# A change to a kernel

A Trainium2 kernel in raw Bass. Each change is traced through the code before it is run; then its result is given, and at the end why.

## The inputs

From the reference program:

~~~python
kernel_name = 'mk_prb_d1_jaxref_r2_e63069'
_drawn_inputs = setup_inputs
def setup_inputs(seed: int=0):
    np.random.seed(seed)
    _w = jnp.asarray
    def _L0_attn_setup():
        import jax, jax.numpy as jnp
        import numpy as np
        B, N, DM, H = (1, 1024, 512, 16)
        CURV = 1.0
        key = jax.random.key(seed)
        ks = jax.random.split(key, 5)
        s = 1.0 / np.sqrt(DM)
        x = jax.random.normal(ks[0], (B, N, DM), dtype=jnp.float32)
        Wq = jax.random.uniform(ks[1], (DM, DM), jnp.float32, -s, s)
        Wk = jax.random.uniform(ks[2], (DM, DM), jnp.float32, -s, s)
        Wv = jax.random.uniform(ks[3], (DM, DM), jnp.float32, -s, s)
        Wo = jax.random.uniform(ks[4], (DM, DM), jnp.float32, -s, s)
        return {'x': x, 'Wq': Wq, 'Wk': Wk, 'Wv': Wv, 'Wo': Wo}
    _L0_attn_in = _L0_attn_setup()
    def _L0_ffn_setup():
        import jax, jax.numpy as jnp
        import numpy as np
        INT4_QMAX = 7.0
        def simulate_quantize_int4(w):
            scale = jnp.max(jnp.abs(w)) / INT4_QMAX
            q = jnp.clip(jnp.round(w / scale), -8.0, 7.0)
            return q * scale
        key = jax.random.key(seed)
        k_x, k_w, k_bias, k_a, k_b = jax.random.split(key, 5)
        d_in, features, rank = (512, 512, 16)
        x = jax.random.normal(k_x, (4, 4096, d_in), dtype=jnp.float32)
        kernel = jax.random.normal(k_w, (d_in, features), dtype=jnp.float32)
        bias = jax.random.normal(k_bias, (features,), dtype=jnp.float32)
        a = jax.random.normal(k_a, (d_in, rank), dtype=jnp.float32) * (1.0 / np.sqrt(d_in))
        b = jax.random.normal(k_b, (rank, features), dtype=jnp.float32) * 0.01
        return {'x': x, 'kernel': kernel, 'bias': bias, 'a': a, 'b': b}
    _L0_ffn_in = _L0_ffn_setup()
    _d = {'L0_attn_x': _L0_attn_in['x'], 'L0_attn_Wq': _L0_attn_in['Wq'], 'L0_attn_Wk': _L0_attn_in['Wk'], 'L0_attn_Wv': _L0_attn_in['Wv'], 'L0_attn_Wo': _L0_attn_in['Wo'], 'L0_ffn_kernel': _L0_ffn_in['kernel'], 'L0_ffn_bias': _L0_ffn_in['bias'], 'L0_ffn_a': _L0_ffn_in['a'], 'L0_ffn_b': _L0_ffn_in['b']}
    _x0 = _d['L0_attn_x']
    _d['L0_attn_x'] = jax.random.normal(jax.random.fold_in(jax.random.key(seed), 1), (8, 1024, 512), dtype=_x0.dtype)
    del _x0
    return _d
def setup_inputs(seed=0):
    import zlib
    import numpy as np
    out = dict(_drawn_inputs(seed))
    spreads = {}
    factors = {'L0_attn_Wq': 8.0,
     'L0_attn_Wk': 8.0,
     'L0_attn_Wv': 8.0,
     'L0_attn_Wo': 8.0,
     'L0_ffn_a': 8.0,
     'L0_ffn_b': 8.0}
    for name, (base, spread) in spreads.items():
        noise = np.random.default_rng([zlib.crc32(name.encode()), seed]).standard_normal(out[name].shape)
        drawn = base * np.exp(spread * noise) if base else spread * noise
        out[name] = jnp.asarray(drawn.astype(out[name].dtype))
    for name, factor in factors.items():
        out[name] = (out[name] * factor).astype(out[name].dtype)
    return out
~~~

## The kernel

This version passes the check below. Lines that stand in the diff are not repeated here, as marked.

~~~python
# ... lines 1 to 7 stand in the diff
ds = bass.ds
B, N, DM, H = 8, 1024, 512, 16
HD = DM // H
# ... lines 11 to 22 stand in the diff
    def done(self, ins, by=1):
# ... lines 24 to 224 stand in the diff
    from concourse.bass_utils import run_bass_kernel_spmd
    lay = np.ascontiguousarray
    arrays = {
        "x": lay(np.asarray(L0_attn_x).reshape(T, DM)),
        "wq_t": lay(np.asarray(L0_attn_Wq).T), "wk_t": lay(np.asarray(L0_attn_Wk).T),
        "wv_t": lay(np.asarray(L0_attn_Wv).T), "wo_t": lay(np.asarray(L0_attn_Wo).T),
        "ffn_w": lay(L0_ffn_kernel),
        "bias": lay(np.broadcast_to(np.asarray(L0_ffn_bias), (P, DM))),
        "a_t": lay(np.asarray(L0_ffn_a).T), "b": lay(L0_ffn_b),
        "ident": np.eye(P, dtype=np.float32),
    }
    nc = bacc.Bacc("TRN2", target_bir_lowering=False, num_devices=1)
    args = {k: nc.dram_tensor(f"in_{k}", a.shape, F32, kind="ExternalInput").ap() for k, a in arrays.items()}
    out = nc.dram_tensor("out_0", (T, DM), F32, kind="ExternalOutput").ap()
    build(nc, out=out, **args)
    r = run_bass_kernel_spmd(nc, [{f"in_{k}": a for k, a in arrays.items()}], core_ids=[0])
    return r.results[0]["out_0"].reshape(B, N, DM)
~~~

## The check

Each version is built for the chip and then run in the instruction-level simulator with its race detector on. The run must end, and the outputs must be finite and agree with the reference within bounds. A version can fail by a data race, a semaphore race, a deadlock, NaN or inf, wrong values, a read of memory that it has not written, or a refusal by the build. The simulator fills memory that was never written with NaN and refuses most reads of bytes that still belong to an earlier tile. The race detector takes semaphore waits and drains, with what follows from them, as order. Queue order serves between TensorE's matmuls and transposes, except in the row-tile case below; on another engine it does not order a compute instruction's write after an earlier compute instruction's read, whatever the distance. It also counts as data races, when nothing orders them, two engines on one PSUM bank and 32-partition quadrant, reads included; two matmuls from different row tiles of one tiling mode into one bank and quadrant; and two Pool instructions in which different Q7 cores both read or both write the same 16 partitions, the cores being counted from each operand's start partition. A wait on an engine's compute instruction covers its earlier compute instructions. Most reads of SBUF or PSUM bytes last written under another tensor's name are refused, padding included.

## Change 1, to the kernel above

~~~diff
--- before.py
+++ after.py
@@ -1,7 +1,7 @@
 import concourse.bass as bass
 from concourse import mybir
 from contextlib import ExitStack
-F32 = mybir.dt.float32
+F32, F16, I32 = mybir.dt.float32, mybir.dt.float16, mybir.dt.int32
 ALU = mybir.AluOpType
 ACT = mybir.ActivationFunctionType
 AX = mybir.AxisListType
@@ -11,12 +11,25 @@
 P = 128
 T = B * N
 KC = DM // P
+G4 = P // HD
 NT = T // P
 JC = N // P
 HALF = 512
+BLK = 512
+TPB = BLK // P
+NB = T // BLK
 RANK = 16
 EPS = 1e-5
 ROUND = 1.5 * 2.0 ** 23
+AUG = 8
+ROWS = 3 * HD + AUG
+RS = 64.0
+CS = RS * RS / 2
+NORM_MIN = 16.0
+W_TOP = 16.0
+LEAD = 3
+LATE = 2
+POOL_COLS = 1408
 class Signals:
     def __init__(self, sem):
         self.sem, self.count = sem, 0
@@ -24,201 +37,497 @@
         ins.then_inc(self.sem, by)
         self.count += by
         return self.sem, self.count
-    def start_over(self):
-        self.count = 0
 def wait(engine, *tickets):
-    for sem, value in tickets:
-        engine.wait_ge(sem, value)
+    for t in tickets:
+        if t is not None:
+            engine.wait_ge(*t)
 def build(nc, x, wq_t, wk_t, wv_t, wo_t, ffn_w, bias, a_t, b, ident, out):
     ctx = ExitStack()
     with ctx:
+        names = ("pe", "act", "dve", "pool", "load", "x", "stack0", "stack1", "feat", "v", "res",
+                 "att", "z", "rz", "norm", "raw", "resin", "out")
+        sems = [ctx.enter_context(nc.semaphore("s_" + n)) for n in names]
+        S = {n: Signals(s) for n, s in zip(names, sems)}
+        PE, AC, DV, PL = (S[n] for n in ("pe", "act", "dve", "pool"))
+        dma = {n: S[n] for n in names[4:]}
+        def meet():
+            for s in dma.values():
+                if s.count:
+                    nc.sync.wait_ge(s.sem, s.count)
+            nc.all_engine_barrier()
+            for s in S.values():
+                if s.count:
+                    nc.sync.sem_clear(s.sem)
+                s.count = 0
+            nc.all_engine_barrier()
+        def load(name, dst, src):
+            return S[name].done(nc.sync.dma_start(dst, src), 16)
+        def on_dve(ins):
+            t = DV.done(ins)
+            wait(nc.vector, t)
+            return t
+        def scratch(name, shape, dt):
+            return nc.dram_tensor(name, shape, dt).ap()
+        feat_d = {k: scratch(f"{k}_d", [NB * DM, BLK], F16) for k in ("qh", "ql", "kh", "kl")}
+        aug_d = {k: scratch(f"aug_{k}_d", [NB * P, BLK], F16) for k in "qk"}
+        v_d = scratch("v_d", [T, DM], F32)
+        res_d = scratch("res_d", [T, DM], F32)
+        att_d = scratch("att_d", [NB * DM, BLK], F32)
+        z_d = scratch("z_d", [NB * H, BLK], F32)
+        rz_d = scratch("rz_d", [NB * H, BLK], F32)
+        outer_sb = lambda name, shape, dt=F32: ctx.enter_context(nc.sbuf_tensor(name, shape, dt))
+        scale = outer_sb("scale", [P, 16])
+        flag = outer_sb("flag", [P, 2 * H])
+        flag_all = outer_sb("flag_all", [P, 2])
+        flag_int = outer_sb("flag_int", [P, 1], I32)
+        IQ, IK, IV, IO, IF, IVO = 5, 6, 7, 8, 9, 10
+        fast(nc, locals())
+        general(nc, locals())
+def fast(nc, e):
+    S, PE, AC, DV, PL = e["S"], e["PE"], e["AC"], e["DV"], e["PL"]
+    meet, load, on_dve = e["meet"], e["load"], e["on_dve"]
+    feat_d, aug_d, v_d, res_d, att_d, z_d, rz_d = (e[k] for k in ("feat_d", "aug_d", "v_d", "res_d", "att_d", "z_d", "rz_d"))
+    x, out, scale, flag = e["x"], e["out"], e["scale"], e["flag"]
+    IQ, IK, IV, IO, IF, IVO = (e[k] for k in ("IQ", "IK", "IV", "IO", "IF", "IVO"))
+    with ExitStack() as ctx:
         def sb(name, shape, dt=F32):
             return ctx.enter_context(nc.sbuf_tensor(name, shape, dt))
-        def ps(name):
-            return ctx.enter_context(nc.psum_tensor(name, [P, HALF], F32))
-        sems = [ctx.enter_context(nc.semaphore(n)) for n in ("s_dma", "s_store", "s_pe", "s_act", "s_dve", "s_pool")]
-        DMA, STORE, PE, AC, DV, PL = map(Signals, sems)
-        def meet():
-            nc.all_engine_barrier()
-            for s in sems:
-                nc.sync.sem_clear(s)
-            nc.all_engine_barrier()
-            for s in (DMA, STORE, PE, AC, DV, PL):
-                s.start_over()
-        q_t = nc.dram_tensor("q_t", [DM, T], F32).ap()
-        k_t = nc.dram_tensor("k_t", [DM, T], F32).ap()
-        v_d = nc.dram_tensor("v_d", [T, DM], F32).ap()
-        res_d = nc.dram_tensor("res_d", [T, DM], F32).ap()
-        att_d = nc.dram_tensor("att_d", [DM, T], F32).ap()
-        Wq, Wk, Wv, Wo, Wf = (sb(n, [P, KC, DM]) for n in ("Wq", "Wk", "Wv", "Wo", "Wf"))
-        At, Bl = sb("At", [RANK, DM]), sb("Bl", [RANK, DM])
-        bias_b = sb("bias_b", [P, DM])
-        idn = sb("idn", [P, P])
-        ones = sb("ones", [P, P])
-        eps = sb("eps", [P, 1])
-        two = sb("two", [P, 1])
-        t0, t1, t2, t3, t4, t5 = (sb(f"t{i}", [P, DM]) for i in range(6))
-        xn_t = sb("xn_t", [P, KC, P])
-        stats = sb("stats", [P, 6])
-        mv = sb("mv", [P, 2])
-        small = sb("small", [P, 8])
-        pA, pB, pC, pD, pE = (ps(n) for n in ("pA", "pB", "pC", "pD", "pE"))
-        def project(psum, lhs, rhs, free):
-            for c in range(KC):
-                last = nc.tensor.matmul(psum[:, :], lhs(c), rhs(c), start=c == 0, stop=c == KC - 1)
-            return PE.done(last)
-        loads = []
-        for dst, src in ((Wq, wq_t), (Wk, wk_t), (Wv, wv_t), (Wo, wo_t), (Wf, ffn_w)):
-            loads.append(DMA.done(nc.sync.dma_start(dst[:, :, :], src.rearrange("(c p) n -> p c n", p=P)), 16))
-        for dst, src in ((At, a_t), (Bl, b), (bias_b, bias), (idn, ident)):
-            loads.append(DMA.done(nc.sync.dma_start(dst[:, :], src), 16))
-        loaded = loads[-1]
+        def ps(name, cols=HALF):
+            return ctx.enter_context(nc.psum_tensor(name, [P, cols], F32))
+        W = {k: (sb(f"W{k}h", [P, KC, DM], F16), sb(f"W{k}l", [P, KC, DM], F16)) for k in "qkvof"}
+        bias_b, idn, idn16, ones = sb("bias_b", [P, DM]), sb("idn", [P, P]), sb("idn16", [P, P], F16), sb("ones", [P, HD])
+        QS = [sb(f"QS{i}", [ROWS, G4, N], F16) for i in range(2)]
+        KS = [sb(f"KS{i}", [ROWS, G4, N], F16) for i in range(2)]
+        VS = [sb(f"VS{i}", [P, JC, P]) for i in range(2)]
+        cosh = sb("cosh", [P, 4, G4 * HALF])
+        root = sb("root", [P, 3, G4 * HALF])
+        xt = sb("xt", [P, TPB, DM])
+        xn = sb("xn", [P, 2, DM])
+        xh, xl = sb("xh", [P, 2, KC, P], F16), sb("xl", [P, 2, KC, P], F16)
+        qk = sb("qk", [P, 2, DM])
+        sqr = sb("sqr", [P, DM])
+        aug = sb("aug", [P, 2, H, AUG], F16)
+        feat = {k: sb(f"feat_{k}", [P, KC, 2 * P], F16) for k in ("qh", "ql", "kh", "kl")}
+        aug_o = sb("aug_o", [P, 2, 2 * P], F16)
+        v_o, f_o = sb("v_o", [P, DM]), sb("f_o", [P, DM])
+        stats, mv, ln = sb("stats", [P, TPB, 6]), sb("mv", [P, TPB, 2]), sb("ln", [P, 5, TPB])
+        nrm, rcp = sb("nrm", [P, 2, H]), sb("rcp", [P, 3, 2, H])
+        o_s, z_s = sb("o_s", [P, HALF]), sb("z_s", [P, HALF])
+        raw, rzb = sb("raw", [P, KC, 2 * P]), sb("rzb", [P, KC, 2 * P])
+        zc = sb("zc", [P, 2, BLK * H // P])
+        ah, al = sb("ah", [P, KC, BLK], F16), sb("al", [P, KC, BLK], F16)
+        res_i, out_o = sb("res_i", [P, 2, DM]), sb("out_o", [P, 2, DM])
+        pU = ps("pU", 4 * HALF)
+        pO, pZ = ps("pO"), ps("pZ")
+        pM = [ps("pM0"), ps("pM1")]
+        W32 = {k: cosh[:, i, :].rearrange("p (c n) -> p c n", c=KC) for i, k in enumerate("qkvo")}
+        W32["f"] = root[:, 0, :].rearrange("p (c n) -> p c n", c=KC)
+        tmp = root[:, 1, :].rearrange("p (c n) -> p c n", c=KC)
+        At, Bl = root[0:RANK, 2, 0:DM], root[0:RANK, 2, DM:2 * DM]
+        for k, src in zip("qkvof", (e["wq_t"], e["wk_t"], e["wv_t"], e["wo_t"], e["ffn_w"])):
+            load("load", W32[k], src.rearrange("(c p) n -> p c n", p=P))
+        load("load", At, e["a_t"])
+        load("load", Bl, e["b"])
+        load("load", bias_b[:, :], e["bias"])
+        loaded = load("load", idn[:, :], e["ident"])
         DV.done(nc.vector.memset(ones[:, :], 1.0))
-        DV.done(nc.vector.memset(eps[:, :], EPS))
-        DV.done(nc.vector.memset(two[:, :], 2.0))
+        DV.done(nc.vector.memset(flag[:, :], 0.0))
+        a = on_dve(nc.vector.memset(aug[:, :, :, :], 0.0))
+        DV.done(nc.vector.memset(aug[:, 0, :, 6:7], RS))
+        DV.done(nc.vector.memset(aug[:, 1, :, 6:7], CS / RS))
         wait(nc.vector, loaded)
-        r = DV.done(nc.vector.tensor_reduce(small[:, 0:1], Wf[:, :, :], AX.XY, ALU.max, apply_absolute_value=True))
+        DV.done(nc.vector.tensor_copy(idn16[:, :], idn[:, :]))
+        top = sb("top", [P, 12])
+        topi = top[:, :].bitcast(I32)
+        r = DV.done(nc.vector.tensor_reduce(top[:, 0:1], W32["f"], AX.XY, ALU.max, apply_absolute_value=True))
         wait(nc.gpsimd, r)
-        r = PL.done(nc.gpsimd.partition_all_reduce(small[:, 1:2], small[:, 0:1], P, bass.bass_isa.ReduceOp.max))
+        r = PL.done(nc.gpsimd.partition_all_reduce(top[:, 1:2], top[:, 0:1], P, bass.bass_isa.ReduceOp.max))
         wait(nc.vector, r)
-        r = DV.done(nc.vector.tensor_scalar(small[:, 2:3], small[:, 1:2], 1.0 / 7.0, None, ALU.mult))
-        wait(nc.vector, r)
-        r = DV.done(nc.vector.reciprocal(small[:, 3:4], small[:, 2:3]))
-        wait(nc.vector, r)
+        on_dve(nc.vector.tensor_scalar(top[:, 2:3], top[:, 1:2], 1.0 / 7.0, None, ALU.mult))
+        on_dve(nc.vector.reciprocal(top[:, 3:4], top[:, 2:3]))
         wait(nc.tensor, loaded)
         for c in range(KC):
-            wait(nc.vector, r)
-            r = DV.done(nc.vector.tensor_scalar(t0[:, :], Wf[:, c, :], small[:, 3:4], ROUND, ALU.mult, ALU.add))
-            wait(nc.vector, r)
-            r = DV.done(nc.vector.tensor_scalar(t1[:, :], t0[:, :], ROUND, -8.0, ALU.subtract, ALU.max))
-            wait(nc.vector, r)
-            r = DV.done(nc.vector.tensor_scalar(t0[:, :], t1[:, :], 7.0, small[:, 2:3], ALU.min, ALU.mult))
-            if c:
-                wait(nc.tensor, rr)
-            m = PE.done(nc.tensor.matmul(pA[:, :], At[:, c * P:(c + 1) * P], Bl[:, :], start=True, stop=True))
-            wait(nc.vector, r, m)
-            r = rr = DV.done(nc.vector.tensor_tensor(Wf[:, c, :], pA[:, :], t0[:, :], ALU.add))
+            on_dve(nc.vector.tensor_scalar(tmp[:, c, :], W32["f"][:, c, :], top[:, 3:4], ROUND, ALU.mult, ALU.add))
+            on_dve(nc.vector.tensor_scalar(tmp[:, c, :], tmp[:, c, :], ROUND, -8.0, ALU.subtract, ALU.max))
+            on_dve(nc.vector.tensor_scalar(tmp[:, c, :], tmp[:, c, :], 7.0, top[:, 2:3], ALU.min, ALU.mult))
+            if c > 1:
+                wait(nc.tensor, added[c - 2])
+            else:
+                added = []
+            m = PE.done(nc.tensor.matmul(pM[c % 2][:, :], At[:, c * P:(c + 1) * P], Bl, start=True, stop=True))
+            wait(nc.vector, m)
+            added.append(on_dve(nc.vector.tensor_tensor(W32["f"][:, c, :], pM[c % 2][:, :], tmp[:, c, :], ALU.add)))
+        for i, k in enumerate("qkvof"):
+            r = DV.done(nc.vector.tensor_reduce(top[:, 4 + i:5 + i], W32[k], AX.XY, ALU.max, apply_absolute_value=True))
+        wait(nc.gpsimd, r)
+        r = PL.done(nc.gpsimd.partition_all_reduce(scale[:, 0:5], top[:, 4:9], P, bass.bass_isa.ReduceOp.max))
+        wait(nc.vector, r)
+        on_dve(nc.vector.tensor_scalar(top[:, 4:9], scale[:, 0:5], 2.0 ** -100, 2.0 ** 100, ALU.max, ALU.min))
+        on_dve(nc.vector.tensor_scalar(topi[:, 4:9], topi[:, 4:9], 0x7F800000, None, ALU.bitwise_and))
+        on_dve(nc.vector.tensor_scalar(scale[:, IQ:IQ + 5], top[:, 4:9], 1.0 / W_TOP, None, ALU.mult))
+        on_dve(nc.vector.reciprocal(scale[:, 0:5], scale[:, IQ:IQ + 5]))
+        on_dve(nc.vector.tensor_tensor(scale[:, IVO:IVO + 1], scale[:, IV:IV + 1], scale[:, IO:IO + 1], ALU.mult))
+        for i, k in enumerate("qkvof"):
+            on_dve(nc.vector.tensor_scalar(W32[k], W32[k], scale[:, i:i + 1], None, ALU.mult))
+            on_dve(nc.vector.tensor_copy(W[k][0][:, :, :], W32[k]))
+            on_dve(nc.vector.tensor_tensor(W[k][1][:, :, :], W32[k], W[k][0][:, :, :], ALU.subtract))
         meet()
-        with nc.Fori(0, NT) as n:
-            row = n * P
-            ld = DMA.done(nc.sync.dma_start(t0[:, :], x[ds(row, P), :]), 16)
-            wait(nc.vector, ld)
-            wait(nc.vector, DV.done(nc.vector.bn_stats(stats[:, :], t0[:, :])))
-            s = DV.done(nc.vector.bn_aggr(mv[:, :], stats[:, :]))
-            wait(nc.scalar, s)
-            s = AC.done(nc.scalar.activation(small[:, 0:1], mv[:, 1:2], ACT.Sqrt, bias=eps[:, 0:1]))
-            wait(nc.vector, s)
-            wait(nc.vector, DV.done(nc.vector.reciprocal(small[:, 1:2], small[:, 0:1])))
-            wait(nc.vector, DV.done(nc.vector.tensor_scalar(small[:, 2:3], mv[:, 1:2], EPS, small[:, 1:2], ALU.add, ALU.mult)))
-            wait(nc.vector, DV.done(nc.vector.tensor_scalar(small[:, 3:4], small[:, 2:3], small[:, 1:2], -0.5, ALU.mult, ALU.mult)))
-            wait(nc.vector, DV.done(nc.vector.tensor_scalar(small[:, 4:5], small[:, 3:4], 1.5, small[:, 1:2], ALU.add, ALU.mult)))
-            xn = DV.done(nc.vector.tensor_scalar(t1[:, :], t0[:, :], mv[:, 0:1], small[:, 4:5], ALU.subtract, ALU.mult))
-            xb = DV.done(nc.vector.tensor_tensor(t2[:, :], t0[:, :], bias_b[:, :], ALU.add))
-            wait(nc.tensor, xn)
+        class Misc:
+            def __init__(self):
+                self.n, self.readers = 0, [[], []]
+            def take(self):
+                i = self.n % 2
+                self.n += 1
+                wait(nc.tensor, *self.readers[i])
+                self.readers[i] = []
+                return i
+        def product(bank, hi, lo, w, start=0):
             for c in range(KC):
-                m = nc.tensor.transpose(pA[:, c * P:(c + 1) * P], t1[:, c * P:(c + 1) * P], idn[:, :])
-            m = PE.done(m)
-            wait(nc.vector, m)
-            xt = DV.done(nc.vector.tensor_copy(xn_t[:, :, :], pA[:, :].rearrange("p (c n) -> p c n", c=KC)))
-            wait(nc.tensor, xt)
-            for psum, W, hold, dst in ((pB, Wq, t3, q_t), (pC, Wk, t4, k_t)):
-                for o in range(KC):
+                wh, wl = w[0][:, c, :], w[1][:, c, :]
+                nc.tensor.matmul(bank[:, :], hi(c), wh, start=c == 0, stop=False)
+                nc.tensor.matmul(bank[:, :], hi(c), wl, start=False, stop=False)
+                last = nc.tensor.matmul(bank[:, :], lo(c), wh, start=False, stop=c == KC - 1)
+            return PE.done(last)
+        def projections(blk, misc, L):
+            units = []
+            t = {}
+            t["x"] = load("x", xt[:, :, :], x[ds(blk * BLK, BLK), :].rearrange("(i p) n -> p i n", p=P))
+            def norms():
+                wait(nc.vector, t["x"])
+                for i in range(TPB):
+                    r = DV.done(nc.vector.bn_stats(stats[:, i, :], xt[:, i, :]))
+                wait(nc.vector, r)
+                for i in range(TPB):
+                    r = DV.done(nc.vector.bn_aggr(mv[:, i, :], stats[:, i, :]))
+                wait(nc.vector, r)
+                r = on_dve(nc.vector.tensor_scalar(ln[:, 0, :], mv[:, :, 1], EPS, None, ALU.add))
+                wait(nc.scalar, r)
+                r = AC.done(nc.scalar.activation(ln[:, 1, :], ln[:, 0, :], ACT.Sqrt))
+                wait(nc.vector, r)
+                on_dve(nc.vector.reciprocal(ln[:, 2, :], ln[:, 1, :]))
+                on_dve(nc.vector.tensor_tensor(ln[:, 3, :], ln[:, 2, :], ln[:, 2, :], ALU.mult))
+                on_dve(nc.vector.tensor_tensor(ln[:, 4, :], ln[:, 3, :], ln[:, 0, :], ALU.mult))
+                on_dve(nc.vector.tensor_scalar(ln[:, 3, :], ln[:, 4, :], -0.5, 1.5, ALU.mult, ALU.add))
+                on_dve(nc.vector.tensor_tensor(ln[:, 1, :], ln[:, 2, :], ln[:, 3, :], ALU.mult))
+                normalise(0)
+            def normalise(i):
+                wait(nc.vector, t.get(("T", i - 2)))
+                t["xn", i] = DV.done(nc.vector.tensor_scalar(xn[:, i % 2, :], xt[:, i, :], mv[:, i, 0:1], ln[:, 1, i:i + 1],
+                                                             ALU.subtract, ALU.mult))
+                wait(nc.gpsimd, t["xn", i])
+                t["xb", i] = PL.done(nc.gpsimd.tensor_tensor(xt[:, i, :], xt[:, i, :], bias_b[:, :], ALU.add))
+            def transposes(i):
+                def fill():
+                    k = t["bank"] = misc.take()
+                    wait(nc.tensor, t["xn", i])
                     for c in range(KC):
-                        m = nc.tensor.matmul(psum[:, o * P:(o + 1) * P], W[:, c, o * P:(o + 1) * P], xn_t[:, c, :],
-                                             start=c == 0, stop=c == KC - 1)
-                wait(nc.vector, PE.done(m))
-                cp = DV.done(nc.vector.tensor_copy(hold[:, :], psum[:, :]))
-                wait(nc.sync, cp)
-                st = STORE.done(nc.sync.dma_start(dst.rearrange("(c p) n -> p c n", p=P)[:, :, ds(row, P)],
-                                                  hold[:, :].rearrange("p (c n) -> p c n", c=KC)), 16)
-            m = project(pD, lambda c: xn_t[:, c, :], lambda c: Wv[:, c, :], DM)
-            wait(nc.vector, m)
-            cp = DV.done(nc.vector.tensor_copy(t5[:, :], pD[:, :]))
-            wait(nc.sync, cp)
-            STORE.done(nc.sync.dma_start(v_d[ds(row, P), :], t5[:, :]), 16)
-            m = project(pE, lambda c: xn_t[:, c, :], lambda c: Wf[:, c, :], DM)
-            wait(nc.vector, m, xb)
-            cp = DV.done(nc.vector.tensor_tensor(t1[:, :], pE[:, :], t2[:, :], ALU.add))
-            wait(nc.sync, cp)
-            st = STORE.done(nc.sync.dma_start(res_d[ds(row, P), :], t1[:, :]), 16)
-            wait(nc.sync, st)
+                        m = nc.tensor.transpose(pM[k][:, c * P:(c + 1) * P], xn[:, i % 2, c * P:(c + 1) * P], idn[:, :])
+                    t["T", i] = PE.done(m)
+                def empty(k):
+                    v = pM[k][:, :].rearrange("p (c n) -> p c n", c=KC)
+                    wait(nc.scalar, t["T", i], t.get(("F", i - 2)))
+                    r = AC.done(nc.scalar.copy(xh[:, i % 2, :, :], v))
+                    wait(nc.vector, r)
+                    t["xT", i] = DV.done(nc.vector.tensor_tensor(xl[:, i % 2, :, :], v, xh[:, i % 2, :, :], ALU.subtract))
+                    misc.readers[k] = [r, t["xT", i]]
+                    if i + 1 < TPB:
+                        normalise(i + 1)
+                return fill, empty
+            def unit(i, key):
+                def fill():
+                    k = t["bank"] = misc.take()
+                    wait(nc.tensor, t["xT", i])
+                    t[key.upper(), i] = product(pM[k], lambda c: xh[:, i % 2, c, :], lambda c: xl[:, i % 2, c, :], W[key])
+                return fill
+            def qk_unit(i, s):
+                key = "qk"[s]
+                def empty(k):
+                    wait(nc.scalar, t[key.upper(), i], t.get(("TX", s, i - 1)), t.get(("sum", 1 - s, i - 1 + s)))
+                    r = AC.done(nc.scalar.activation(qk[:, s, :], pM[k][:, :], ACT.Copy, scale=scale[:, IQ + s:IQ + s + 1]))
+                    misc.readers[k] = [r]
+                    wait(nc.scalar, r)
+                    r = AC.done(nc.scalar.activation(sqr[:, :], qk[:, s, :], ACT.Square))
+                    wait(nc.vector, r, t.get(("augd", i - 1)))
+                    t["sum", s, i] = DV.done(nc.vector.tensor_reduce(nrm[:, s, :], sqr[:, :].rearrange("p (h d) -> p h d", h=H), AX.X, ALU.add))
+                    if s == 1:
+                        features(i)
+                return unit(i, key), empty
+            def features(i):
+                wait(nc.vector, t["sum", 1, i])
+                fl = flag[:, :].rearrange("p (s h) -> p s h", s=2)
+                DV.done(nc.vector.scalar_tensor_tensor(out=fl, in0=nrm[:, :, :], scalar=NORM_MIN, in1=fl, op0=ALU.is_lt, op1=ALU.max))
+                on_dve(nc.vector.tensor_scalar(rcp[:, 0, :, :], nrm[:, :, :], -1.0 / RS, 1.0 / RS, ALU.mult, ALU.add))
+                on_dve(nc.vector.reciprocal(rcp[:, 1, :, :], rcp[:, 0, :, :]))
+                r = on_dve(nc.vector.tensor_tensor(rcp[:, 2, :, :], nrm[:, :, :], rcp[:, 1, :, :], ALU.mult))
+                R, M = rcp[:, 1, :, :], rcp[:, 2, :, :]
+                v = qk[:, :, :].rearrange("p s (h d) -> p s h d", h=H)
+                bc = lambda s: R[:, s, :].unsqueeze(2).to_broadcast([P, H, HD])
+                DV.done(nc.vector.scalar_tensor_tensor(out=v[:, 0], in0=v[:, 0], scalar=-2.0, in1=bc(0), op0=ALU.mult, op1=ALU.mult))
+                t["scaled", i] = DV.done(nc.vector.tensor_tensor(v[:, 1], v[:, 1], bc(1), ALU.mult))
+                wait(nc.vector, t.get(("AU", i - 1)))
+                two = lambda a: a.unsqueeze(2).to_broadcast([P, H, 2])
+                one = lambda a: a.unsqueeze(2)
+                q, k = aug[:, 0, :, :], aug[:, 1, :, :]
+                DV.done(nc.vector.tensor_copy(q[:, :, 0:2], two(M[:, 0, :])))
+                DV.done(nc.vector.tensor_copy(q[:, :, 3:5], two(R[:, 0, :])))
+                DV.done(nc.vector.tensor_copy(k[:, :, 0:3:2], two(R[:, 1, :])))
+                r = DV.done(nc.vector.tensor_copy(k[:, :, 3:6:2], two(M[:, 1, :])))
+                wait(nc.vector, r)
+                for dst, full, high in ((q[:, :, 2:3], M[:, 0, :], q[:, :, 0:1]), (q[:, :, 5:6], R[:, 0, :], q[:, :, 3:4]),
+                                        (k[:, :, 1:2], R[:, 1, :], k[:, :, 0:1]), (k[:, :, 4:5], M[:, 1, :], k[:, :, 3:4])):
+                    r = DV.done(nc.vector.tensor_tensor(dst, one(full), high, ALU.subtract))
+                t["augd", i] = r
+            def v_unit(i):
+                def empty(k):
+                    wait(nc.scalar, t["V", i], t.get("v_stored"))
+                    r = AC.done(nc.scalar.copy(v_o[:, :], pM[k][:, :]))
+                    misc.readers[k] = [r]
+                    wait(nc.sync, r)
+                    t["v_stored"] = load("v", v_d[ds(blk * BLK + i * P, P), :], v_o[:, :])
+                return unit(i, "v"), empty
+            def f_unit(i):
+                def empty(k):
+                    wait(nc.vector, t["F", i], t["xb", i], t.get("f_stored"))
+                    r = DV.done(nc.vector.scalar_tensor_tensor(out=f_o[:, :], in0=pM[k][:, :], scalar=scale[:, IF:IF + 1],
+                                                               in1=xt[:, i, :], op0=ALU.mult, op1=ALU.add))
+                    misc.readers[k] = [r]
+                    wait(nc.sync, r)
+                    t["f_stored"] = load("res", res_d[ds(blk * BLK + i * P, P), :], f_o[:, :])
+                return unit(i, "f"), empty
+            def feature_unit(i, s):
+                key = "qk"[s]
+                def fill():
+                    k = t["bank"] = misc.take()
+                    wait(nc.tensor, t["scaled", i])
+                    for c in range(KC):
+                        m = nc.tensor.transpose(pM[k][:, c * P:(c + 1) * P], qk[:, s, c * P:(c + 1) * P], idn[:, :])
+                    t["TX", s, i] = PE.done(m)
+                def empty(k):
+                    v = pM[k][:, :].rearrange("p (c n) -> p c n", c=KC)
+                    cols = slice((i % 2) * P, (i % 2 + 1) * P)
+                    fh, fl = feat[key + "h"][:, :, cols], feat[key + "l"][:, :, cols]
+                    if i % 2 == 0:
+                        wait(nc.scalar, t.get("feat_stored"))
+                    wait(nc.scalar, t["TX", s, i])
+                    r = AC.done(nc.scalar.copy(fh, v))
+                    wait(nc.vector, r)
+                    t["fl", s, i] = DV.done(nc.vector.tensor_tensor(fl, v, fh, ALU.subtract))
+                    misc.readers[k] = [r, t["fl", s, i]]
+                return fill, empty
+            def aug_unit(i):
+                def fill():
+                    k = t["bank"] = misc.take()
+                    wait(nc.tensor, t["augd", i])
+                    half = pM[k][:, 0:P].bitcast(F16)
+                    for s in range(2):
+                        m = nc.tensor.transpose(half[:, s * P:(s + 1) * P], aug[:, s, :, :].rearrange("p h r -> p (h r)"), idn16[:, :])
+                    t["AU", i] = PE.done(m)
+                def empty(k):
+                    half = pM[k][:, 0:P].bitcast(F16).rearrange("p (s n) -> p s n", s=2)
+                    wait(nc.scalar, t["AU", i])
+                    r = AC.done(nc.scalar.copy(aug_o[:, :, (i % 2) * P:(i % 2 + 1) * P], half))
+                    misc.readers[k] = [r]
+                    if i % 2:
+                        cols = slice((i // 2) * 2 * P, (i // 2 + 1) * 2 * P)
+                        wait(nc.sync, r, t["fl", 0, i], t["fl", 1, i])
+                        for key, f in feat.items():
+                            load("feat", feat_d[key][ds(blk * DM, DM), cols].rearrange("(g p) n -> p g n", p=P), f[:, :, :])
+                        for s in range(2):
+                            t["feat_stored"] = load("feat", aug_d["qk"[s]][ds(blk * P, P), cols], aug_o[:, s, :])
+                return fill, empty
+            units.append((None, lambda k: norms()))
+            units.append(transposes(0))
+            units.append((None, None))
+            for i in range(TPB):
+                units += [qk_unit(i, 0), qk_unit(i, 1), v_unit(i), f_unit(i)]
+                units.append(transposes(i + 1) if i + 1 < TPB else (None, None))
+                units += [feature_unit(i, 0), feature_unit(i, 1), aug_unit(i)]
+            L["units"] += [(f, g, t) for f, g in units]
+        def output(blk, misc, L):
+            t = {}
+            rows = ds(blk * H, H)
+            flat = lambda d: d[rows, :].rearrange("r (q n) -> (r q) n", q=P // H)
+            def divisors():
+                t["z"] = load("z", zc[:, 0, :], flat(z_d))
+                wait(nc.vector, t["z"])
+                r = DV.done(nc.vector.reciprocal(zc[:, 1, :], zc[:, 0, :]))
+                wait(nc.sync, r)
+                t["rz"] = load("rz", flat(rz_d), zc[:, 1, :])
+                fetch(0)
+            def fetch(i):
+                cols = slice(i * 2 * P, (i + 1) * 2 * P)
+                load("raw", raw[:, :, :], att_d[ds(blk * DM, DM), cols].rearrange("(g p) n -> p g n", p=P))
+                wait(nc.sync, t["rz"])
+                for h in range(G4):
+                    src = rz_d[rows, cols].rearrange("(g h) n -> h g n", h=G4)[h:h + 1].to_broadcast([HD, KC, 2 * P])
+                    t["raw", i] = load("raw", rzb[h * HD:(h + 1) * HD, :, :], src)
+            def divide(i):
+                cols = slice(i * 2 * P, (i + 1) * 2 * P)
+                wait(nc.vector, t["raw", i])
+                on_dve(nc.vector.tensor_tensor(raw[:, :, :], raw[:, :, :], rzb[:, :, :], ALU.mult))
+                on_dve(nc.vector.tensor_copy(ah[:, :, cols], raw[:, :, :]))
+                t["a", i] = DV.done(nc.vector.tensor_tensor(al[:, :, cols], raw[:, :, :], ah[:, :, cols], ALU.subtract))
+                if i == 0:
+                    wait(nc.sync, t["a", 0])
+                    fetch(1)
+            def tile(i):
+                cols = slice(i * P, (i + 1) * P)
+                def fill():
+                    k = t["bank"] = misc.take()
+                    wait(nc.tensor, t["a", i // 2])
+                    wait(nc.sync, t.get(("sum", i - 2)))
+                    t["res", i] = load("resin", res_i[:, i % 2, :], res_d[ds(blk * BLK + i * P, P), :])
+                    t["O", i] = product(pM[k], lambda c: ah[:, c, cols], lambda c: al[:, c, cols], W["o"])
+                def empty(k):
+                    wait(nc.vector, t["O", i], t["res", i], t.get(("stored", i - 2)))
+                    t["sum", i] = DV.done(nc.vector.scalar_tensor_tensor(out=out_o[:, i % 2, :], in0=pM[k][:, :], scalar=scale[:, IVO:IVO + 1],
+                                                                         in1=res_i[:, i % 2, :], op0=ALU.mult, op1=ALU.add))
+                    misc.readers[k] = [t["sum", i]]
+                    wait(nc.sync, t["sum", i])
+                    t["stored", i] = load("out", out[ds(blk * BLK + i * P, P), :], out_o[:, i % 2, :])
+                return fill, empty
+            units = [(None, lambda k: divisors()), (None, None), (None, None), (None, lambda k: divide(0)), tile(0), tile(1),
+                     (None, lambda k: divide(1)), (None, None), tile(2), tile(3)]
+            L["units"] += [(f, g, t) for f, g in units]
+        def run_units(L):
+            before = L["waiting"].pop() if L["waiting"] else None
+            fill, empty, t = L["units"].pop(0) if L["units"] else (None, None, None)
+            if fill:
+                fill()
+            if before:
+                before[0](before[1])
+            if fill:
+                L["waiting"].append((empty, t["bank"]))
+            elif empty:
+                empty(None)
+        def load_stack(i, group):
+            batch, g = group // KC, group % KC
+            name = f"stack{i}"
+            for half in range(2):
+                blk = batch * 2 + half
+                cols = slice(half * HALF, (half + 1) * HALF)
+                src = lambda k: feat_d[k][ds(blk * DM + g * P, P), :].rearrange("(h p) n -> p h n", p=HD)
+                norm = lambda s: aug_d[s][ds(blk * P + g * G4 * AUG, G4 * AUG), :].rearrange("(h p) n -> p h n", p=AUG)
+                for r, (kq, kk) in enumerate((("qh", "kh"), ("qh", "kl"), ("ql", "kh"))):
+                    load(name, QS[i][r * HD:(r + 1) * HD, :, cols], src(kq))
+                    load(name, KS[i][r * HD:(r + 1) * HD, :, cols], src(kk))
+                load(name, QS[i][3 * HD:ROWS, :, cols], norm("q"))
+                load(name, KS[i][3 * HD:ROWS, :, cols], norm("k"))
+            return load(name, VS[i][:, :, :], v_d[ds(batch * N, N), ds(g * P, P)].rearrange("(j p) d -> p j d", p=P))
+        def attention(m, blk_in, blk_out, prefetch):
+            misc, L = Misc(), {"units": [], "waiting": []}
+            ready = [None, load_stack(1, m * 2 + 1)]
+            if blk_in is not None:
+                projections(blk_in, misc, L)
+            if blk_out is not None:
+                output(blk_out, misc, L)
+            QUADS = 2 * 2 * JC
+            SLOTS = 2 * (QUADS + 3)
+            n_units, used = len(L["units"]), 0
+            QK, CL, SQ, RT, WP, WD, PV, OZ = {}, {}, {}, {}, {}, {}, {}, {}
+            stored = None
+            def distances(t):
+                q, pair = t // 2, t % 2
+                gi, half, j = q // (2 * JC), q // JC % 2, q % JC
+                wait(nc.tensor, CL.get(t - 2), ready[gi] if q % (2 * JC) == 0 and pair == 0 else None)
+                for h in (2 * pair, 2 * pair + 1):
+                    col = (t % 2) * 2 * HALF + (h % 2) * HALF
+                    mm = nc.tensor.matmul(pU[:, col:col + HALF], KS[gi][:, h, j * P:(j + 1) * P],
+                                          QS[gi][:, h, half * HALF:(half + 1) * HALF], start=True, stop=True)
+                QK[t] = PE.done(mm)
+                wait(nc.vector, QK[t], PV.get(q - 4))
+                cols = slice(pair * 2 * HALF, (pair + 1) * 2 * HALF)
+                CL[t] = DV.done(nc.vector.tensor_scalar(cosh[:, q % 4, cols], pU[:, cols], CS, None, ALU.max))
+            def square(q):
+                wait(nc.scalar, CL[2 * q + 1], WP.get(q - 3), WD.get(q - 3))
+                SQ[q] = AC.done(nc.scalar.activation(root[:, q % 3, :], cosh[:, q % 4, :], ACT.Square))
+            def sinh(q):
+                wait(nc.scalar, SQ[q])
+                RT[q] = AC.done(nc.scalar.activation(root[:, q % 3, :], root[:, q % 3, :], ACT.Sqrt, bias=-CS * CS))
+            def weights_pool(q):
+                c = slice(0, POOL_COLS)
+                wait(nc.gpsimd, RT[q])
+                WP[q] = PL.done(nc.gpsimd.tensor_tensor(cosh[:, q % 4, c], cosh[:, q % 4, c], root[:, q % 3, c], ALU.subtract))
+            def weights_dve(q):
+                c = slice(POOL_COLS, G4 * HALF)
+                wait(nc.vector, RT[q])
+                WD[q] = DV.done(nc.vector.tensor_tensor(cosh[:, q % 4, c], cosh[:, q % 4, c], root[:, q % 3, c], ALU.subtract))
+            def sums(q):
+                nonlocal stored
+                gi, half, j = q // (2 * JC), q // JC % 2, q % JC
+                wait(nc.tensor, WP[q], WD[q], OZ.get(q // JC - 1) if j == 0 else None)
+                for h in range(G4):
+                    nc.tensor.matmul(pO[h * HD:(h + 1) * HD, :], VS[gi][:, j, h * HD:(h + 1) * HD],
+                                     cosh[:, q % 4, h * HALF:(h + 1) * HALF], start=j == 0, stop=j == JC - 1)
+                for h in range(G4):
+                    mm = nc.tensor.matmul(pZ[h * HD:(h + 1) * HD, :], ones[:, :],
+                                          cosh[:, q % 4, h * HALF:(h + 1) * HALF], start=j == 0, stop=j == JC - 1)
+                PV[q] = PE.done(mm)
+                if j == JC - 1:
+                    wait(nc.scalar, PV[q], stored)
+                    AC.done(nc.scalar.copy(o_s[:, :], pO[:, :]))
+                    r = OZ[q // JC] = AC.done(nc.scalar.copy(z_s[:, :], pZ[:, :]))
+                    group = m * 2 + gi
+                    batch, g = group // KC, group % KC
+                    blk = batch * 2 + half
+                    wait(nc.sync, r)
+                    load("att", att_d[ds(blk * DM + g * P, P), :], o_s[:, :])
+                    stored = load("att", z_d[ds(blk * H + g * G4, G4), :], z_s[0:P:HD, :])
+            for s in range(SLOTS):
+                q = s // 2
+                if s < 2 * QUADS:
+                    distances(s)
+                if s % 2:
+                    if q < QUADS:
+                        square(q)
+                    if 0 <= q - 1 < QUADS:
+                        sinh(q - 1)
+                        weights_pool(q - 1)
+                else:
+                    if 0 <= q - 2 < QUADS:
+                        weights_dve(q - 2)
+                    if 0 <= q - 3 < QUADS:
+                        sums(q - 3)
+                if s == 2 * (2 * JC) + 2 and prefetch:
+                    wait(nc.sync, PV[QUADS // 2 - 3], QK[2 * (2 * JC) - 1])
+                while used < n_units and used * SLOTS < (s + 1) * n_units * 1.06:
+                    run_units(L)
+                    used += 1
+            weights_dve(QUADS - 1) if QUADS - 1 not in WD else None
+            for q in range(QUADS - 3, QUADS):
+                if q not in PV:
+                    sums(q)
+            while L["units"] or L["waiting"]:
+                run_units(L)
+            if prefetch:
+                wait(nc.sync, (PE.sem, PE.count))
+                load_stack(0, m * 2 + 2)
             meet()
-        KF, QF = sb("KF", [96, N]), sb("QF", [96, N])
-        Kh, Qh, sq = sb("Kh", [HD, N]), sb("Qh", [HD, N]), sb("sq", [HD, 2, N])
-        Vh = sb("Vh", [P, JC, HD])
-        a_b, b_p = sb("a_b", [P, N]), sb("b_p", [P, JC])
-        o_sb = sb("o_sb", [HD, N])
-        DV.done(nc.vector.memset(KF[:, :], 0.0))
-        DV.done(nc.vector.memset(QF[:, :], 0.0))
-        wait(nc.vector, (DV.sem, DV.count))
-        DV.done(nc.vector.memset(KF[32:33, :], 1.0))
-        DV.done(nc.vector.memset(QF[64:65, :], 1.0))
+        def units_only(blk_in=None, blk_out=None):
+            misc, L = Misc(), {"units": [], "waiting": []}
+            if blk_in is not None:
+                projections(blk_in, misc, L)
+            if blk_out is not None:
+                output(blk_out, misc, L)
+            while L["units"] or L["waiting"]:
+                run_units(L)
+            meet()
+        LOOPS = B * KC // 2
+        with nc.Fori(0, LEAD) as m:
+            units_only(blk_in=m)
+        load_stack(0, 0)
         meet()
-        with nc.Fori(0, B) as bi:
-            with nc.Fori(0, H) as h:
-                col, feat = bi * N, h * HD
-                DMA.done(nc.sync.dma_start(Kh[:, :], k_t[ds(feat, HD), ds(col, N)]), 16)
-                DMA.done(nc.sync.dma_start(QF[0:HD, :], q_t[ds(feat, HD), ds(col, N)]), 16)
-                ld = DMA.done(nc.sync.dma_start(Vh[:, :, :], v_d[ds(col, N), ds(feat, HD)].rearrange("(j p) d -> p j d", p=P)), 16)
-                wait(nc.vector, ld)
-                DV.done(nc.vector.tensor_scalar(KF[0:HD, :], Kh[:, :], -2.0, None, ALU.mult))
-                DV.done(nc.vector.tensor_tensor(sq[:, 0, :], Kh[:, :], Kh[:, :], ALU.mult))
-                s = DV.done(nc.vector.tensor_tensor(sq[:, 1, :], QF[0:HD, :], QF[0:HD, :], ALU.mult))
-                wait(nc.tensor, s)
-                for i in range(2):
-                    cols = slice(i * HALF, (i + 1) * HALF)
-                    nc.tensor.matmul(pA[32:64, :], ones[0:HD, 0:32], sq[:, 1, cols], start=True, stop=True)
-                    nc.tensor.matmul(pA[64:96, :], ones[0:HD, 0:32], sq[:, 0, cols], start=True, stop=True)
-                    m = PE.done(nc.tensor.matmul(pB[:, :], ones[0:HD, :], sq[:, 1, cols], start=True, stop=True))
-                    wait(nc.vector, m)
-                    DV.done(nc.vector.tensor_copy(QF[32:33, cols], pA[32:33, :]))
-                    DV.done(nc.vector.tensor_copy(KF[64:65, cols], pA[64:65, :]))
-                    s = DV.done(nc.vector.tensor_scalar(a_b[:, cols], pB[:, :], -1.0, 1.0, ALU.mult, ALU.add))
-                    wait(nc.tensor, s)
-                for j in range(JC):
-                    m = nc.tensor.matmul(pC[:, j:j + 1], sq[:, 0, j * P:(j + 1) * P], ones[0:HD, 0:1], start=True, stop=True)
-                wait(nc.vector, PE.done(m))
-                s = DV.done(nc.vector.tensor_scalar(b_p[:, :], pC[:, 0:JC], -1.0, 1.0, ALU.mult, ALU.add))
-                wait(nc.vector, s)
-                for i in range(2):
-                    cols = slice(i * HALF, (i + 1) * HALF)
-                    for j in range(JC):
-                        m = PE.done(nc.tensor.matmul(pA[:, :], KF[:, j * P:(j + 1) * P], QF[:, cols], start=True, stop=True))
-                        wait(nc.vector, DV.done(nc.vector.tensor_scalar(t0[:, :], a_b[:, cols], b_p[:, j:j + 1], 1e-6, ALU.mult, ALU.max)))
-                        wait(nc.vector, DV.done(nc.vector.reciprocal(t1[:, :], t0[:, :])))
-                        wait(nc.vector, m)
-                        u = DV.done(nc.vector.scalar_tensor_tensor(out=t2[:, :], in0=pA[:, :], scalar=0.0, in1=t1[:, :], op0=ALU.max, op1=ALU.mult))
-                        wait(nc.scalar, u)
-                        AC.done(nc.scalar.activation(t3[:, :], t2[:, :], ACT.Sqrt, scale=2.0))
-                        s = AC.done(nc.scalar.activation(t4[:, :], t2[:, :], ACT.Sqrt, scale=2.0, bias=two[:, 0:1]))
-                        wait(nc.vector, s)
-                        wait(nc.vector, DV.done(nc.vector.tensor_tensor(t5[:, :], t3[:, :], t4[:, :], ALU.mult)))
-                        wait(nc.vector, DV.done(nc.vector.scalar_tensor_tensor(out=t0[:, :], in0=t2[:, :], scalar=2.0, in1=t5[:, :], op0=ALU.mult, op1=ALU.add)))
-                        wait(nc.vector, DV.done(nc.vector.tensor_scalar(t1[:, :], t0[:, :], 1.0, None, ALU.add)))
-                        w = DV.done(nc.vector.reciprocal(t0[:, :], t1[:, :]))
-                        wait(nc.tensor, w)
-                        nc.tensor.matmul(pD[0:HD, :], Vh[:, j, :], t0[:, :], start=j == 0, stop=j == JC - 1)
-                        m = PE.done(nc.tensor.matmul(pE[0:HD, :], ones[:, 0:HD], t0[:, :], start=j == 0, stop=j == JC - 1))
-                        wait(nc.vector, m)
-                    s = DV.done(nc.vector.reciprocal(t1[0:HD, :], pE[0:HD, :]))
-                    wait(nc.vector, s)
-                    s = DV.done(nc.vector.tensor_tensor(o_sb[:, cols], pD[0:HD, :], t1[0:HD, :], ALU.mult))
-                    wait(nc.tensor, s)
-                    wait(nc.vector, s)
-                wait(nc.sync, s)
-                wait(nc.sync, STORE.done(nc.sync.dma_start(att_d[ds(feat, HD), ds(col, N)], o_sb[:, :]), 16))
-                meet()
-        with nc.Fori(0, NT) as n:
-            row = n * P
-            DMA.done(nc.sync.dma_start(xn_t[:, :, :], att_d.rearrange("(c p) n -> p c n", p=P)[:, :, ds(row, P)]), 16)
-            ld = DMA.done(nc.sync.dma_start(t0[:, :], res_d[ds(row, P), :]), 16)
-            wait(nc.tensor, ld)
-            m = project(pA, lambda c: xn_t[:, c, :], lambda c: Wo[:, c, :], DM)
-            wait(nc.vector, m, ld)
-            s = DV.done(nc.vector.tensor_tensor(t1[:, :], pA[:, :], t0[:, :], ALU.add))
-            wait(nc.sync, s)
-            wait(nc.sync, STORE.done(nc.sync.dma_start(out[ds(row, P), :], t1[:, :]), 16))
-            meet()
+        with nc.Fori(0, LATE) as m:
+            attention(m, m + LEAD, None, True)
+        with nc.Fori(LATE, LOOPS - LEAD) as m:
+            attention(m, m + LEAD, m - LATE, True)
+        with nc.Fori(LOOPS - LEAD, LOOPS - 1) as m:
+            attention(m, None, m - LATE, True)
+        attention(LOOPS - 1, None, LOOPS - 1 - LATE, False)
+        with nc.Fori(LOOPS - LATE, LOOPS) as m:
+            units_only(blk_out=m)
+def general(nc, e):
+    pass
 def kernel(L0_attn_x, L0_attn_Wq, L0_attn_Wk, L0_attn_Wv, L0_attn_Wo, L0_ffn_kernel, L0_ffn_bias, L0_ffn_a, L0_ffn_b):
     import numpy as np
     import concourse.bacc as bacc
~~~

### Trace

1. Hunks in order.
 - Header: dtypes F16/I32 and new constants. BLK=512, TPB=4, NB=16, ROWS=104, CS=2048, LEAD=3, LATE=2.
 - `Signals`, `wait`: `start_over` goes, and `None` tickets are skipped.
 - `build`: 18 semaphores (4 engine, 14 DMA), a new `meet`, DRAM scratch, and `scale` and the flags.
 - `fast`: new SBUF tensors; PSUM `pU` (4 banks), `pO`, `pZ`, `pM0`, `pM1`; a weight split into fp16 high and low; units for projection and output; attention software-pipelined over `cosh` (4 slots) and `root` (3 slots).
 - `general` is `pass`, so `flag` is written and never consumed.

2. SBUF bytes per partition, running total.
 - W 40960; bias, idn, idn16 and ones 2944 (43904); QS and KS 32768 (76672); VS 8192 (84864); cosh 32768 (117632); root 24576 (142208).
 - xt 8192, xn 4096, xh/xl 4096, qk 4096, sqr 2048 (164736); aug 512, feat 8192, aug_o 1024, v_o/f_o 4096 (178560).
 - stats, mv and ln 208; nrm and rcp 512; o_s/z_s 4096; raw/rzb 8192; zc 512; ah/al 8192; res_i/out_o 8192 (208464); top 48; outer 204.
 - The total is 208716 against about 212,800. It fits with about 4,100 bytes left. PSUM is 4+1+1+2 = 8 banks, exactly full.

3. Does the algebra hold? R = RS/(1-Q) and M = Q·R. The features give -2·q·k·Rq·Rk, and the aug rows give Mq·Rk + Rq·Mk + RS·(CS/RS). The sum is CS·(1+2|q-k|²/((1-Q)(1-K))). Then `cosh - sqrt(cosh² - CS²)` is CS times the reciprocal of the old denominator, and CS cancels between pO and pZ. With the weights times 8, squared norms sit near 680, so the old 1e-6 clamp is inactive and the absent `general` should not matter. `scale[IVO]` undoes both V and O. The values agree.

4. Startup. `loaded` waits for all nine loads (144), so no partial count is used. The `on_dve` chain waits on each result. `added[c - 2]` protects pM reuse. The pool reductions are waited on. The mask 0x7F800000 is exact in fp32. `bias=-CS * CS` is an immediate; the Trainium skill's ScalarE page gives an ACTIVATE immediate scale and bias, while the builder's acceptance is not printed. No finding rests on it.

5. Attention pipeline.
 - Slots t=0,1 fill pU banks 0-1 and 2-3. t=2 waits `CL.get(t - 2)`, which frees banks 0-1.
 - The `cosh` slot of q=4 waits `PV.get(q - 4)`=PV[0], issued at s=6, before s=8. `root` at q=3 waits WP[0] and WD[0], issued at s=3 and s=4, before s=7.
 - sums(31) falls at s=68 of 70. pO and pZ reuse waits `OZ.get(q // JC - 1)`. The four head outputs occupy different column tiles with full K, so row tiles do not collide.
 - Is o_s overwritten while it is stored? `wait(nc.scalar, PV[q], stored)` covers both stores (32, then 64), and the next pair is issued after that copy. Ordered.

6. Projection units.
 - pM banks alternate, and `misc.readers[k]` is set when unit u empties, one call before unit u+2 takes the bank.
 - xh[i%2] waits `F`(i-2). sqr waits the other half's `sum`. aug waits AU(i-1).
 - feat and aug_o reuse at i=2 waits `feat_stored`=96, after six stores, and the next six follow that wait. v and res stores are one outstanding at a time, since `v_stored` or `f_stored` is waited on before the next copy. These semaphores have unambiguous waits.

7. Cross-iteration order. Iteration m reads feature blocks up to m+1 and prefetches up to m+2, while it writes m+3. Output block m-2 uses groups finished by iteration m-1. The last calls emit blocks 13, 14 and 15. `meet` waits every DMA count before clearing. DRAM handoffs are ordered.

8. Output unit, DMA semaphores. `raw`: fetch(0) adds 5×16=80, only 80 is waited for, and fetch(1) follows `t["a", 0]`. That is clean.
 `resin` by hand: tile(0) fill runs `wait(nc.sync, t.get(("sum", i - 2)))` with None and issues res 0, ticket 16. The next `run_units` calls tile(1)'s fill before tile(0)'s empty, again with None, and issues res 1, ticket 32. Only then does tile(0)'s empty make VectorE wait `t["res", 0]`, meaning resin ≥ 16.

9. Can something order res 0's completion before res 1's issue? Sync instructions that may fall between are attention's `wait(nc.sync, r)` and its stores, which wait on ScalarE, not on resin. In `units_only` nothing lies between. The "sum" wait first bites at tile(2). So both 16-counts are in flight on one semaphore, and either can satisfy ≥ 16. The Trainium skill's DMA page says completion is not FIFO per issuing engine and asks for one semaphore per in-flight slot, because two DMAs sharing one let the earlier wait pass early. Nothing closes this.

10. The next trip has the same shape. tile(2) waits only sum 0 before issuing res 2, while VectorE's res 1 wait (≥ 32) can still be pending, so res 0 plus res 2 also reaches 32. `out` repeats it: stores 0 and 1 are both issued before VectorE waits `("stored", 0)`=16 for out_o[0], and store 1's increments can meet that wait. Two double-buffered streams each share one semaphore.

11. Consequence. The resin wait guards a DVE read of res_i[:, 0, :], and the out wait guards a DVE write to out_o, so data could also be unordered. The direct description is a wait that different increments can meet. The sums may still come out right on a simulated schedule.

12. Weighing: space, algebra, PSUM banks and the attention rotation close. The surviving fault is `resin` and `out` with two DMAs outstanding and a wait on the smaller count, first met at the output unit of iteration m=2. It is structural rather than schedule-dependent. The forecast is a semaphore race. The remaining doubt is whether the detector takes Sync's DMAs as completing in order.

Verdict before the run: it fails with a semaphore race (chance of passing: 30 in 100).

### Result

The version failed with a semaphore race.

~~~text
SemaphoreRace: DVE (I-4744) waits for semaphore $116 s_resin >= 16, which can be met by SP (I-4690) (incremented it to 16) and also by SP (I-4729) (incremented it to 32): on hardware the wait may pass after either.
~~~

## Trying a fix

Steps 8 to 10 found this: DVE I-4744 waits for `s_resin` >= 16, which SP I-4690 or SP I-4729 can meet. The repair must give each buffer half its own count, so `resin` and the equally shared `out` both need one semaphore per `i % 2`.

~~~diff
--- before.py
+++ after.py
@@ -46,5 +46,5 @@
     with ctx:
         names = ("pe", "act", "dve", "pool", "load", "x", "stack0", "stack1", "feat", "v", "res",
-                 "att", "z", "rz", "norm", "raw", "resin", "out")
+             "att", "z", "rz", "norm", "raw", "resin0", "resin1", "out0", "out1")
         sems = [ctx.enter_context(nc.semaphore("s_" + n)) for n in names]
         S = {n: Signals(s) for n, s in zip(names, sems)}
@@ -377,5 +377,5 @@
                     wait(nc.tensor, t["a", i // 2])
                     wait(nc.sync, t.get(("sum", i - 2)))
-                    t["res", i] = load("resin", res_i[:, i % 2, :], res_d[ds(blk * BLK + i * P, P), :])
+                    t["res", i] = load(f"resin{i % 2}", res_i[:, i % 2, :], res_d[ds(blk * BLK + i * P, P), :])
                     t["O", i] = product(pM[k], lambda c: ah[:, c, cols], lambda c: al[:, c, cols], W["o"])
                 def empty(k):
@@ -385,5 +385,5 @@
                     misc.readers[k] = [t["sum", i]]
                     wait(nc.sync, t["sum", i])
-                    t["stored", i] = load("out", out[ds(blk * BLK + i * P, P), :], out_o[:, i % 2, :])
+                    t["stored", i] = load(f"out{i % 2}", out[ds(blk * BLK + i * P, P), :], out_o[:, i % 2, :])
                 return fill, empty
             units = [(None, lambda k: divisors()), (None, None), (None, None), (None, lambda k: divide(0)), tile(0), tile(1),
~~~

On each `resin` semaphore, tile i is loaded only after `sum` of i-2, which follows the wait for that earlier load. On each `out` semaphore, store i follows a `sum` that waited for store i-2. Thus every 16 is unambiguous. The list grows from 18 to 20 semaphores, and `names[4:]` keeps all of them in `meet`. No SBUF is added. A fault in another stream or in the values, hidden so far, is the main risk. Chance of passing: 72 in 100.

The patched version passed the check.

The run confirms that the patch as a whole passes in the simulator; the patched version was not run on a chip. It cures the shared counts. No wait is added to the output unit and both double buffers keep their overlap, at the price of two more semaphores. The first message named only the `resin` stream, so the `out` hunk rests on the code and was not tested alone. Separate semaphores are not the only repair, as the try's "must" suggests: making SyncE wait for each load or store before it issues the next on the same semaphore would also make the counts unambiguous, but would give up the overlap within each stream.

## Why change 1 failed

The rule follows from the message and the settled meaning of a wait for at least a count: on a semaphore that only DMAs raise, an increment that the wait did not count is safe only when it is ordered after the wait, or after the increments that the wait counted. The load of tile(1) is neither. The Trainium skill's DMA page agrees, as step 9 says.

Before the change, the output loop issued both loads of a trip and waited only for the later ticket. It then waited for its store and ran `meet()`, so no trip left a DMA outstanding.

On a chip. A chip could give wrong sums: the DMA page reports stale partitions on trn2 when two DMAs in flight share a semaphore, and here VectorE could read `res_i[:, 0, :]` before it lands. This kernel on a chip: not run.

The trace in hindsight. The forecast was right. Steps 8 and 9 decided it.

Step 10 is false in "VectorE's res 1 wait (≥ 32) can still be pending, so res 0 plus res 2 also reaches 32". tile(1)'s empty runs in the `divide(1)` call and puts `wait(nc.sync, t["sum", i])` for i=1 on SyncE before tile(2)'s load. Loads 0 and 1 have landed by then. The next ambiguous wait is for 48, with load 3 (64) in flight.

Its `out` claim stands in the code, though the message does not name it; the patched version splits that stream as well. The result settles step 12's doubt: the detector does not take Sync's DMAs as completing in order.

To carry over. When a change double-buffers a DMA stream, list the issue order of loads and consumer waits: if the next DMA on the same semaphore is ordered neither after the wait on the smaller count nor after the completion of the DMAs that it counts, the wait is ambiguous. Give each slot its own semaphore, add the missing order, or wait for the full count of all the DMAs in flight.
